# A change to a kernel

A Trainium2 kernel in Tile for eight cores. Each change is traced through the code before it is run; then its result is given, and at the end why.

## The inputs

From the reference program:

~~~python
kernel_name = 'mk_seq_preln_d2_jaxref_r4_504046'
~~~

The reference program's inputs, by name, type and shape, before any split over the cores:

~~~text
L0_attn_y_all: bfloat16 [4, 2048, 256]
L0_attn_Wq: bfloat16 [64, 256]
L0_attn_bq: bfloat16 [64]
L0_attn_Wk: bfloat16 [64, 256]
L0_attn_bk: bfloat16 [64]
L0_attn_Wv: bfloat16 [64, 256]
L0_attn_bv: bfloat16 [64]
L0_attn_Wo: bfloat16 [256, 64]
L0_attn_bo: bfloat16 [256]
L0_ffn_weight: bfloat16 [256, 256]
L0_ffn_bias: bfloat16 [256]
L1_attn_W_Q: bfloat16 [256, 256]
L1_attn_W_K: bfloat16 [256, 256]
L1_attn_W_V: bfloat16 [256, 256]
L1_attn_W_O: bfloat16 [256, 256]
L1_ffn_W_r: bfloat16 [256, 256]
L1_ffn_W_k: bfloat16 [256, 256]
L1_ffn_W_v: bfloat16 [256, 256]
L1_ffn_mu_r: bfloat16 [256]
L1_ffn_mu_k: bfloat16 [256]
~~~

## The kernel

This version passes the check below.

~~~python
import heapq
from contextlib import ExitStack
import ml_dtypes
import numpy as np
from concourse import bass, mybir
from concourse.libnrt import ArmIdentity, get_dma_mask_from_physical
BF = mybir.dt.bfloat16
F32 = mybir.dt.float32
ALU = mybir.AluOpType
AF = mybir.ActivationFunctionType
AX = mybir.AxisListType
TS = [256] * 8
NCH = len(TS)
BASE = [sum(TS[:i]) for i in range(NCH)]
KBS = [(c, o) for c in range(NCH) for o in range(TS[c] // 128)]
FAST = 6
BIG = 76.0
LSTAG = [0, 8000, 8000, 8000, 8000, 8000, 8000, 8000]
FDEF = [4, 5, 5, 6, 6, 6, 7, 7]
def run(streams):
    done, started, heap, seq = {}, {}, [], 0
    pend = dict(streams)
    while pend or heap:
        for nm in list(pend):
            fn, deps, dt = pend[nm]
            if all((d[2:] in started) if d.startswith("s:") else (d in done) for d in deps):
                t0 = max([0] + [started[d[2:]] if d.startswith("s:") else done[d] for d in deps]) + dt
                started[nm] = t0
                heapq.heappush(heap, (t0, seq, nm, fn()))
                seq += 1
                del pend[nm]
        t, _, nm, g = heapq.heappop(heap)
        try:
            dt = next(g)
            heapq.heappush(heap, (t + dt, seq, nm, g))
            seq += 1
        except StopIteration:
            done[nm] = t
def input_shard_spec():
    return {
        "L0_attn_y_all": (("core_a", "core_b"), None, None),
        "L1_attn_W_Q": ("hbm", None),
        "L1_attn_W_K": ("hbm", None),
        "L1_attn_W_V": ("hbm", None),
    }
def _tables():
    bf = ml_dtypes.bfloat16
    t = {}
    p = np.arange(128)
    t["ident"] = np.eye(128, dtype=np.float32).astype(bf)
    for L in sorted(set(TS)):
        o = L // 2
        mk = np.zeros((2, 128, L // 128, o), np.float32)
        mq = np.zeros((2, o // 128, 128, L), np.float32)
        for h in range(2):
            kpos = np.concatenate([h * o + np.arange(o), (1 - h) * o + np.arange(o)])
            qpos = h * o + np.arange(o)
            ok = kpos[:, None] <= qpos[None, :]
            mk[h] = np.where(ok, 0.0, -1e30).reshape(L // 128, 128, o).transpose(1, 0, 2)
            mq[h] = np.where(ok.T, 0.0, -1e30).reshape(o // 128, 128, L)
        t[f"mk{L}"] = mk.astype(bf)
        t[f"mq{L}"] = mq.astype(bf)
    t["negk"] = np.where(p[:, None] <= p[None, :], 0.0, -1e30).astype(bf)
    t["negtri"] = np.tile(np.where(p[None, :] <= p[:, None], 0.0, -1e30), (1, 4)).astype(bf)
    theta = (1.0 / np.float32(10000.0) ** (np.arange(0, 16, 2, dtype=np.float32) / np.float32(16))).astype(np.float32)
    ang = np.outer(np.arange(2048, dtype=np.float32), theta).astype(np.float32)
    ang = np.concatenate([ang, ang], -1)
    co = np.tile(np.cos(ang).astype(np.float32).T, (8, 1)).reshape(128, NCH, 1, TS[0])
    si = np.tile(np.sin(ang).astype(np.float32).T, (8, 1)).reshape(128, NCH, 1, TS[0])
    t["cs"] = np.concatenate([co, si], 2).reshape(128, NCH, 2 * TS[0]).astype(bf)
    sel = np.zeros((128, 68), np.float32)
    hm = np.zeros((128, 4), np.float32)
    for r in range(128):
        hm[r, (r % 64) // 16] = 1
        if r < 64:
            sel[r, 64 + r // 16] = 1
        else:
            sel[r, (r - 64) // 16] = 1
    t["sel1"] = sel.astype(bf)
    t["hm"] = hm
    sel0 = np.zeros((65, 65), np.float32)
    sel0[:64, 64] = 1
    t["sel0"] = sel0.astype(bf)
    oh = np.zeros((128, 8, 512), np.float32)
    for j in range(4):
        oh[64 + j, j, :] = 1
        oh[j, 4 + j, :] = 1
    t["oh"] = oh.astype(bf)
    return t
def kernel(tc, ins, outs):
    nc = tc.nc
    dve, act, pool, pe, sp = nc.vector, nc.scalar, nc.gpsimd, nc.tensor, nc.sync
    EP = mybir.EngineType.Pool
    ES = mybir.EngineType.SP
    out = outs[0]
    a0 = {k[len("L0_attn_"):]: v for k, v in ins.items() if k.startswith("L0_attn_")}
    f0 = {k[len("L0_ffn_"):]: v for k, v in ins.items() if k.startswith("L0_ffn_")}
    a1 = {k[len("L1_attn_"):]: v for k, v in ins.items() if k.startswith("L1_attn_")}
    f1 = {k[len("L1_ffn_"):]: v for k, v in ins.items() if k.startswith("L1_ffn_")}
    tabs = {k: nc.inline_tensor(np.ascontiguousarray(v), name="tab_" + k) for k, v in _tables().items()}
    inv = {}
    for k in range(128):
        a = ArmIdentity(k, n=128)
        inv[a.logical] = a.pa
    with ExitStack() as es:
        cp = es.enter_context(tc.sbuf_pool(name="const", bufs=1))
        wp = es.enter_context(tc.sbuf_pool(name="work", bufs=2))
        w1 = es.enter_context(tc.sbuf_pool(name="work1", bufs=2))
        pw = es.enter_context(tc.sbuf_pool(name="pexp", bufs=4))
        dp = es.enter_context(tc.tile_pool(name="dram", bufs=1, space=bass.MemoryType.DRAM))
        psS = es.enter_context(tc.psum_pool(name="psS", bufs=2))
        psA = es.enter_context(tc.psum_pool(name="psA", bufs=1))
        psL = es.enter_context(tc.psum_pool(name="psL", bufs=2))
        psP = es.enter_context(tc.psum_pool(name="psP", bufs=1))
        def ct(shape, dt, name):
            return cp.tile(shape, dt, name=name)
        def psum(stream):
            pl = psL if stream == "L" else psP
            def mm():
                return pl.tile([128, 512], F32, name="mm" + stream, tag="mm")
            def mmb():
                return pl.tile([128, 1024], BF, name="mmb" + stream, tag="mm")
            return mm, mmb
        def scratch(stream, nf, nb_):
            pf = es.enter_context(tc.sbuf_pool(name="f" + stream, bufs=nf))
            pb = es.enter_context(tc.sbuf_pool(name="b" + stream, bufs=nb_))
            def tf(n, name):
                return pf.tile([128, 512], F32, name=name + stream, tag="f")[:, 0:n]
            def tb(n, name):
                return pb.tile([128, 512], BF, name=name + stream, tag="b")[:, 0:n]
            return tf, tb
        mmL, mmbL = psum("L")
        mmP, mmbP = psum("P")
        tfL, tbL = scratch("L", 4, 6)
        tfP, tbP = scratch("P", 1, 10)
        tfF, tbF = scratch("F", 2, 4)
        h_sp = sp.partition_id() % 2
        y = a0["y_all"]
        xin = [ct([128, TS[c] // 128, 256], BF, f"xin{c}") for c in range(NCH)]
        def load_x(c):
            o = TS[c] // 2
            nb = o // 128
            sp.dma_start(out=xin[c][:, 0:nb, :],
                         in_=y[0, bass.ds(h_sp * o + BASE[c], o), :].rearrange("(i p) d -> p i d", p=128))
            sp.dma_start(out=xin[c][:, nb:2 * nb, :],
                         in_=y[0, bass.ds(h_sp * (-o) + (BASE[c] + o), o), :].rearrange("(i p) d -> p i d", p=128))
        def ldw(name, shape, src, e, dt=BF):
            t_ = ct(shape, dt, "raw_" + name)
            e.dma_start(out=t_[:], in_=src)
            return t_
        def wfull(w):
            return w[:, :].rearrange("(i p) d -> p i d", p=128)
        load_x(0)
        warm = ct([1, 2], F32, "warm")
        dve.memset(warm[:], 0.0)
        act.activation(warm[:], warm[:], AF.Exp)
        wkq = ct([128, 256], BF, "raw_kq")
        act.dma_start(out=wkq[0:64, :], in_=a0["Wk"][:, :])
        act.dma_start(out=wkq[64:128, :], in_=a0["Wq"][:, :])
        ident = ldw("ident", [128, 128], tabs["ident"][:, :], act)
        wv0 = ldw("v0", [64, 256], a0["Wv"][:, :], act)
        wo0 = ldw("o0", [128, 2, 64], a0["Wo"][:, :].rearrange("(i p) d -> p i d", p=128), act)
        bk0b = ldw("bk0", [64, 1], a0["bk"].rearrange("(p o) -> p o", o=1), pool)
        bq0b = ldw("bq0", [64, 1], a0["bq"].rearrange("(p o) -> p o", o=1), pool)
        bv0b = ldw("bv0", [64, 1], a0["bv"].rearrange("(p o) -> p o", o=1), pool)
        bo0b = ct([65, 256], BF, "bo0b")
        pool.dma_start(out=bo0b[64:65, :], in_=a0["bo"].rearrange("(o d) -> o d", o=1))
        f0w = ldw("f0w", [128, 2, 256], wfull(f0["weight"]), pool)
        biasW = ct([128, 256], BF, "biasW")
        dve.memset(biasW[:], 0.0)
        pool.dma_start(out=biasW[0:1, :], in_=f0["bias"].rearrange("(o d) -> o d", o=1))
        MQ = ct([128, 256], BF, "MQ")
        MK = {}
        for L in sorted(set(TS)):
            MK[L] = ct([128, L // 128, L // 2], BF, f"MK{L}")
        def load_mk(L):
            sp.dma_start(out=MK[L][:], in_=tabs[f"mk{L}"][bass.ds(h_sp, 1), :, :, :].rearrange("o p j q -> p (o j) q"))
        sp.dma_start(out=MQ[:], in_=tabs["mq256"][bass.ds(h_sp, 1), 0, :, :].rearrange("o p k -> p (o k)"))
        load_mk(256)
        load_x(1)
        sel0 = ldw("sel0", [65, 65], tabs["sel0"][:, :], sp)
        w1k = ldw("w1k", [128, 256], a1["W_K"][:, :], sp)
        w1q = ldw("w1q", [128, 256], a1["W_Q"][:, :], sp)
        w1v = ldw("w1v", [128, 256], a1["W_V"][:, :], sp)
        hm = ldw("hm", [128, 4], tabs["hm"][:, :], sp, F32)
        CS = ct([128, NCH, 2 * TS[0]], BF, "CS")
        sp.dma_start(out=CS[:, 0:2, :], in_=tabs["cs"][:, 0:2, :])
        KZ = [ct([128, 8, TS[c]], BF, f"KZ{c}") for c in range(NCH)]
        sp.dma_start(out=KZ[0][:], in_=tabs["oh"][:, :, 0:TS[0]])
        negtri = ldw("negtri", [128, 512], tabs["negtri"][:, :], sp)
        negk = ldw("negk", [128, 128], tabs["negk"][:, :], sp)
        sel1 = ldw("sel1", [128, 68], tabs["sel1"][:, :], sp)
        sp.dma_start(out=KZ[1][:], in_=tabs["oh"][:, :, 0:TS[1]])
        load_x(2)
        sp.dma_start(out=CS[:, 2:NCH, :], in_=tabs["cs"][:, 2:NCH, :])
        w1o = ldw("w1o", [128, 2, 256], wfull(a1["W_O"]), sp)
        wr = ldw("wr", [128, 2, 256], wfull(f1["W_r"]), sp)
        wk = ldw("wk", [128, 2, 256], wfull(f1["W_k"]), sp)
        wv = ldw("wv", [128, 2, 256], wfull(f1["W_v"]), sp)
        mub = ct([128, 2, 2], BF, "mub")
        sp.dma_start(out=mub[:, 0, :], in_=f1["mu_r"].rearrange("(k p) -> p k", p=128), allow_slow_non_contiguous=True)
        sp.dma_start(out=mub[:, 1, :], in_=f1["mu_k"].rearrange("(k p) -> p k", p=128), allow_slow_non_contiguous=True)
        for c in range(2, NCH):
            sp.dma_start(out=KZ[c][:], in_=tabs["oh"][:, :, 0:TS[c]])
        for c in range(3, NCH):
            load_x(c)
        KT0 = [ct([65, TS[c]], BF, f"KT0_{c}") for c in range(NCH)]
        QT0 = [ct([65, TS[c] // 2], BF, f"QT0_{c}") for c in range(NCH)]
        V0 = [ct([128, TS[c] // 128, 65], BF, f"V0_{c}") for c in range(NCH)]
        VA = [ct([128, TS[c] // 128, 8, 17], BF, f"VA{c}") for c in range(NCH)]
        QG0 = [ct([68, TS[c]], BF, f"QG0_{c}") for c in range(NCH)]
        QG1 = [ct([128, TS[c]], BF, f"QG1_{c}") for c in range(NCH)]
        XT = [ct([128, 2, 2, TS[c] // 2], BF, f"XT{c}") for c in range(NCH)]
        XH = [ct([128, 256], F32, f"XH{c}") for c in range(NCH)]
        X2 = [ct([128, TS[c] // 256, 256], F32, f"X2_{c}") for c in range(NCH)]
        CT = [ct([128, TS[c] + 1], BF, f"CT{c}") for c in range(NCH)]
        RC = [ct([128, 2, max(TS[c] // 2 + 1, 129)], BF, f"RC{c}") for c in range(NCH)]
        SBG = [c >= NCH - 2 for c in range(NCH)]
        GB = [ct([128, 8, TS[c]], BF, f"GB{c}") if SBG[c] else dp.tile([8, 128, TS[c]], BF, name=f"GB{c}") for c in range(NCH)]
        SUM1 = ct([128, NCH, 2, 16], F32, "SUM1")
        dve.memset(SUM1[:], 1.0)
        SUM0 = ct([128, NCH, 2], F32, "SUM0")
        dve.memset(SUM0[:], 1.0)
        km0 = [ct([65, 1], F32, f"km0_{c}") for c in range(NCH)]
        km1 = [ct([68, 1], F32, f"km1_{c}") for c in range(NCH)]
        ones128 = ct([128, 128], BF, "ones128")
        nhalf = ct([128, 4], F32, "nhalf")
        dve.memset(ones128[:], 1.0)
        dve.memset(nhalf[:], -0.5)
        Wo0 = ct([65, 257], BF, "Wo0")
        bvp = ct([64, 65], BF, "bvp")
        mn0 = ct([128, 65], BF, "mn0")
        mxn = ct([128, 68], BF, "mxn")
        dve.memset(Wo0[0:64, 256:257], 0.0)
        dve.memset(Wo0[64:65, 256:257], 1.0)
        dve.memset(bvp[:], 0.0)
        dve.memset(mn0[:], 0.0)
        dve.memset(mxn[:], 0.0)
        def init_chunk(e, c):
            e.memset(KT0[c][64:65, :], 1.0)
            e.memset(V0[c][:, :, 64:65], 1.0)
            e.memset(VA[c][:, :, :, 16:17], 1.0)
            e.memset(QG1[c][0:64, :], 0.0)
        init_chunk(dve, 0)
        for c in range(NCH):
            dve.memset(XH[c][:], 0.0)
        dve.memset(CT[0][:, 0:1], 0.0)
        bk0 = ct([64, 1], F32, "bk0")
        bq0 = ct([64, 1], F32, "bq0")
        bq8 = ct([64, 1], F32, "bq8")
        def tr(outap, inap):
            n = inap.shape[0]
            pe.transpose(outap, inap, ident[0:n, 0:n])
        K20 = float(2 ** 20 + 1)
        MAG = float(1.5 * 2 ** 14)
        Wkq = ct([128, 2, 128], BF, "Wkq")
        Wv0 = ct([128, 2, 64], BF, "Wv0")
        Wf0 = ct([128, 2, 256], BF, "Wf0")
        def prep_l0():
            act.copy(bk0[:], bk0b[:])
            act.copy(bq0[:], bq0b[:])
            act.activation(bq8[:], bq0b[:], AF.Copy, scale=0.125)
            ps = mmbL()
            for k in range(2):
                tr(ps[:, k * 128:(k + 1) * 128], wkq[:, k * 128:(k + 1) * 128])
            for k in range(2):
                tr(ps[:, 256 + k * 64:256 + (k + 1) * 64], wv0[:, k * 128:(k + 1) * 128])
            for k in range(2):
                tr(ps[0:64, 512 + k * 128:512 + (k + 1) * 128], wo0[:, k, :])
            act.copy(Wkq[:].rearrange("p k d -> p (k d)"), ps[:, 0:256])
            act.copy(Wv0[:].rearrange("p k d -> p (k d)"), ps[:, 256:384])
            act.copy(Wo0[0:64, 0:256], ps[0:64, 512:768])
        def prep_l0b():
            act.copy(bvp[:, 64:65], bv0b[:])
            ps = mmL()
            pe.matmul(ps[0:65, 0:256], bvp[:], Wo0[0:64, 0:256], start=True, stop=True)
            dve.tensor_tensor(Wo0[64:65, 0:256], ps[64:65, 0:256], bo0b[64:65, :], ALU.add)
            src = f0w[:].rearrange("p i d -> p (i d)")
            q0 = tfL(512, "q0")
            q1 = tfL(512, "q1")
            q2 = tfL(512, "q2")
            fo = tbL(512, "fo")
            act.activation(q0, src, AF.Copy, scale=K20)
            dve.tensor_tensor(q1, q0, src, ALU.subtract)
            dve.tensor_tensor(q2, q0, q1, ALU.subtract)
            dve.tensor_scalar(fo, q2, MAG, MAG, ALU.add, ALU.subtract)
            ps = mmbL()
            for k in range(2):
                for i in range(2):
                    tr(ps[:, k * 256 + i * 128:k * 256 + (i + 1) * 128], fo[:, i * 256 + k * 128:i * 256 + (k + 1) * 128])
            dve.tensor_scalar(Wf0[:].rearrange("p k d -> p (k d)"), ps[:, 0:512], 448.0, -448.0, ALU.min, ALU.max)
        W1 = {}
        def prep_qkv():
            for nm, raw, sc in (("k", w1k, 1.0), ("q", w1q, 0.25), ("v", w1v, 1.0)):
                ps = mmbP()
                for k in range(2):
                    tr(ps[:, k * 128:(k + 1) * 128], raw[:, k * 128:(k + 1) * 128])
                W = ct([128, 2, 128], BF, "W1" + nm)
                act.activation(W[:].rearrange("p k d -> p (k d)"), ps[:, 0:256], AF.Copy, scale=sc)
                W1[nm] = W
                if nm != "v":
                    R = ct([128, 2, 128], BF, "W1r" + nm)
                    s4 = ps[:, 0:256].rearrange("p (kh t d) -> p kh t d", t=2, d=8)
                    d4 = R[:].rearrange("p k (h t d) -> p (k h) t d", t=2, d=8)
                    act.activation(d4[:, :, 0, :], s4[:, :, 1, :], AF.Copy, scale=-sc)
                    act.activation(d4[:, :, 1, :], s4[:, :, 0, :], AF.Copy, scale=sc)
                    W1[nm + "r"] = R
        def tr_full(raw):
            ps = mmbP()
            for k in range(2):
                for i in range(2):
                    tr(ps[:, k * 256 + i * 128:k * 256 + (i + 1) * 128], raw[:, i, k * 128:(k + 1) * 128])
            return ps
        WF = {}
        mu = ct([128, 2, 2], F32, "mu")
        omu = ct([128, 2, 2], F32, "omu")
        def prep_f():
            pool.tensor_copy(mu[:], mub[:])
            pool.tensor_scalar(omu[:], mu[:], -1.0, 1.0, ALU.mult, ALU.add)
            ps = tr_full(w1o)
            WOT = ct([128, 2, 256], BF, "WOT")
            act.copy(WOT[:].rearrange("p k d -> p (k d)"), ps[:, 0:512])
            WF["o"] = WOT
            for nm, raw, mi in (("r", wr, 0), ("k", wk, 1)):
                ps = tr_full(raw)
                A = ct([128, 2, 256], BF, "WA" + nm)
                B = ct([128, 2, 256], BF, "WB" + nm)
                for k in range(2):
                    act.activation(A[:, k, :], ps[:, k * 256:(k + 1) * 256], AF.Copy, scale=mu[:, mi, k:k + 1])
                    act.activation(B[:, k, :], ps[:, k * 256:(k + 1) * 256], AF.Copy, scale=omu[:, mi, k:k + 1])
                WF[nm + "A"], WF[nm + "B"] = A, B
            ps = tr_full(wv)
            Wv_ = ct([128, 2, 256], BF, "WvT")
            act.activation(Wv_[:].rearrange("p k d -> p (k d)"), ps[:, 0:512], AF.Copy, scale=0.5)
            WF["v"] = Wv_
        def LN(src, n, tag, engs, odt=BF):
            st = wp.tile([128, n, 6], F32, name=f"st_{tag}{n}")
            mv = wp.tile([128, n, 2], F32, name=f"mv_{tag}{n}")
            rs = wp.tile([128, n], F32, name=f"rs_{tag}{n}")
            o = tfL(512, "ln_" + tag) if odt == F32 else w1.tile([128, n * 256], BF, name=f"ln_{tag}{n}")
            o = o[:, 0:n * 256].rearrange("p (i d) -> p i d", d=256)
            for i in range(n):
                dve.bn_stats(st[:, i, :], src[:, i, :])
                dve.bn_aggr(mv[:, i, :], st[:, i, :])
            pool.tensor_scalar(rs[:], mv[:, :, 1], 1e-5, None, ALU.add)
            pool.tensor_tensor(rs[:], rs[:], nhalf[:, 0:n], ALU.pow)
            if "g" in engs or "a" in engs:
                nb = wp.tile([128, n], F32, name=f"nb_{tag}{n}")
                dve.scalar_tensor_tensor(nb[:], mv[:, :, 0], -1.0, rs[:], ALU.mult, ALU.mult)
            for i in range(n):
                if engs[i] == "v":
                    dve.tensor_scalar(o[:, i, :], src[:, i, :], mv[:, i, 0:1], rs[:, i:i + 1], ALU.subtract, ALU.mult)
                elif engs[i] == "g":
                    pool.tensor_scalar(o[:, i, :], src[:, i, :], rs[:, i:i + 1], nb[:, i:i + 1], ALU.mult, ALU.add)
                else:
                    act.activation(o[:, i, :], src[:, i, :], AF.Identity, bias=nb[:, i:i + 1], scale=rs[:, i:i + 1])
            return o
        def transp(src, n, ps):
            for i in range(n):
                for k in range(2):
                    tr(ps[:, (k * n + i) * 128:(k * n + i + 1) * 128], src[:, i, k * 128:(k + 1) * 128])
        def emit_main(coll):
            semi = [0]
            def newsem():
                semi[0] += 1
                return coll.sems[semi[0] - 1]
            def rank_of(arm):
                return arm.logical % 8
            def target(arm, r):
                return inv[arm.logical - arm.logical % 8 + r]
            def send(arm, dst_rank, dst_ap, src_ap, sem):
                pa = target(arm, dst_rank)
                mask = get_dma_mask_from_physical(arm.pa.phys, pa.phys)
                coll.remote_dma(dst_ap, src_ap, remote_sem=sem, pid=pa.pnc, routing_id=pa.rid, dma_engine_mask=mask)
                return bin(mask).count("1")
            lastF = []
            xhs = [newsem() for _ in range(NCH)]
            def L0(c):
                T = TS[c]
                O = T // 2
                nb = T // 128
                no = O // 128
                fast = c < FAST
                x = xin[c]
                xn = LN(x, nb, "a", "va" if fast else "vv")
                yield 2500 if nb == 2 else 4000
                ps = mmbL()
                transp(xn, nb, ps)
                xT = w1.tile([128, 2, T], BF, name=f"xT0_{T}")
                dve.tensor_copy(xT[:].rearrange("p k t -> p (k t)"), ps[:, 0:2 * T])
                yield 1000
                pa = mmL()
                for k in range(2):
                    pe.matmul(pa[0:64, 0:T], Wkq[:, k, 0:64], xT[:, k, :], start=k == 0, stop=k == 1, skip_group_check=True)
                for k in range(2):
                    pe.matmul(pa[0:64, T:T + O], Wkq[:, k, 64:128], xT[:, k, 0:O], start=False, stop=k == 1, skip_group_check=True)
                for i in range(nb):
                    for k in range(2):
                        pe.matmul(pa[:, T + O + i * 64:T + O + (i + 1) * 64], xT[:, k, i * 128:(i + 1) * 128], Wv0[:, k, :],
                                  start=False, stop=(k == 1), skip_group_check=True)
                vsrc = pa[:, T + O:T + O + nb * 64].rearrange("p (i d) -> p i d", d=64)
                if fast:
                    act.activation(KT0[c][0:64, :], pa[0:64, 0:T], AF.Identity, bias=bk0[:])
                    act.activation(QT0[c][0:64, :], pa[0:64, T:T + O], AF.Identity, bias=bq8[:], scale=0.125)
                    act.copy(V0[c][:, :, 0:64], vsrc)
                else:
                    dve.tensor_scalar(KT0[c][0:64, :], pa[0:64, 0:T], bk0[:], None, ALU.add)
                    dve.tensor_scalar(QT0[c][0:64, :], pa[0:64, T:T + O], bq0[:], 0.125, ALU.add, ALU.mult)
                    dve.tensor_copy(V0[c][:, :, 0:64], vsrc)
                yield 1500
                sq = w1.tile([64, 384], BF, name="sq0")
                pool.tensor_tensor(sq[:, 0:T], KT0[c][0:64, :], KT0[c][0:64, :], ALU.mult)
                if c > 0:
                    pool.tensor_tensor(sq[:, T:T + O], QT0[c][0:64, :], QT0[c][0:64, :], ALU.mult)
                pn = mmL()
                pe.matmul(pn[0:65, 0:T], sel0[0:64, :], sq[:, 0:T], start=True, stop=True, skip_group_check=True)
                kl = wp.tile([65, 1], F32, name="kl0")
                if c == 0:
                    dve.reduce_max(km0[c][64:65, :], pn[64:65, 0:T], AX.X)
                    exact0(c, 0)
                else:
                    pe.matmul(pn[0:65, T:T + O], sel0[0:64, :], sq[:, T:T + O], start=False, stop=True, skip_group_check=True)
                    dve.reduce_max(kl[64:65, :], pn[64:65, 0:T], AX.X)
                    dve.tensor_tensor(km0[c][64:65, :], kl[64:65, :], km0[c - 1][64:65, :], ALU.max)
                    kb_ = wp.tile([65, 1], F32, name="kb0")
                    dve.tensor_scalar(kb_[64:65, :], km0[c][64:65, :], -1.0 / 16, BIG, ALU.mult, ALU.add)
                    dve.tensor_scalar(QT0[c][64:65, :], pn[64:65, T:T + O], -4.0, kb_[64:65, :], ALU.mult, ALU.add)
                yield 2000
                kbs = [kb for kb in KBS if kb[0] <= c]
                per = 512 // O
                av = mmL()
                for g0 in range(0, len(kbs), per):
                    grp = kbs[g0:g0 + per]
                    S = mmL()
                    for s, (cc, j) in enumerate(grp):
                        st = s == 0
                        if cc == c:
                            pe.matmul(S[:, s * O:(s + 1) * O], ident[:], MK[T][:, j, :], start=st, stop=False, skip_group_check=True)
                            st = False
                        pe.matmul(S[:, s * O:(s + 1) * O], KT0[cc][:, j * 128:(j + 1) * 128], QT0[c][:], start=st, stop=True,
                                  skip_group_check=True)
                    P = tbL(512, "P0")
                    act.activation(P[:, 0:len(grp) * O], S[:, 0:len(grp) * O], AF.Exp)
                    for s, (cc, j) in enumerate(grp):
                        pe.matmul(av[0:65, 0:O], V0[cc][:, j, :], P[:, s * O:(s + 1) * O],
                                  start=(g0 + s == 0), stop=(g0 + s == len(kbs) - 1))
                    yield 900 if g0 + per < len(kbs) else 1700
                cx = wp.tile([65, 256], BF, name="cx0")
                if fast:
                    act.copy(cx[:, 0:O], av[0:65, 0:O])
                else:
                    dve.tensor_copy(cx[:, 0:O], av[0:65, 0:O])
                x1 = w1.tile([128, no, 256], F32, name=f"x1_{no}")
                for i in range(no):
                    po = mmL()
                    pe.matmul(po[:, 0:257], cx[:, i * 128:(i + 1) * 128], Wo0[:], start=True, stop=True)
                    rc_ = wp.tile([128, 1], F32, name="rc0")
                    dve.reciprocal(rc_[:], po[:, 256:257])
                    dve.tensor_copy(SUM0[:, c, i:i + 1], po[:, 256:257])
                    dve.scalar_tensor_tensor(x1[:, i, :], po[:, 0:256], rc_[:], x[:, i, :], ALU.mult, ALU.add)
                yield 2000
                xf = LN(x1, no, "b", ("a" if fast else "v") * no, F32).rearrange("p i d -> p (i d)")
                W = no * 256
                yield 2500
                qd, xq = tfL(W, "qd"), tbL(W, "xq")
                dve.scalar_tensor_tensor(qd, xf, K20, xf, ALU.mult, ALU.subtract)
                dve.scalar_tensor_tensor(qd, xf, K20, qd, ALU.mult, ALU.subtract)
                dve.tensor_scalar(xq, qd, MAG, MAG, ALU.add, ALU.subtract)
                yield 1300 if no == 1 else 2000
                ps = mmbL()
                transp(xq.rearrange("p (i d) -> p i d", d=256), no, ps)
                xqT = tbL(2 * O, "xqT")
                dve.tensor_scalar(xqT, ps[:, 0:2 * O], 448.0, -448.0, ALU.min, ALU.max)
                yield 900
                pf = mmL()
                for i in range(no):
                    for k in range(2):
                        pe.matmul(pf[:, i * 256:(i + 1) * 256], xqT[:, k * O + i * 128:k * O + (i + 1) * 128], Wf0[:, k, :],
                                  start=(k == 0 and i == 0), stop=False, skip_group_check=True)
                    pe.matmul(pf[:, i * 256:(i + 1) * 256], ones128[:], biasW[:], start=False, stop=True, skip_group_check=True)
                dve.tensor_tensor(X2[c][:].rearrange("p i d -> p (i d)"), x1[:].rearrange("p i d -> p (i d)"), pf[:, 0:W], ALU.add)
                yield 1000
                xn2 = LN(X2[c], no, "c", ("a" if fast else "v") * no)
                yield 2300
                ps = mmbL()
                transp(xn2, no, ps)
                xs = tbL(2 * O, "xs")
                if fast:
                    act.copy(xs, ps[:, 0:2 * O])
                else:
                    dve.tensor_copy(xs, ps[:, 0:2 * O])
                yield 900
                xs3 = xs.rearrange("p (k t) -> p k t", k=2)
                sem = newsem()
                for arm in tc.SwitchCoreId([EP], n=128):
                    r = rank_of(arm)
                    h = r % 2
                    n = 0
                    for d in (r, r ^ 1):
                        n += send(arm, d, XT[c][:, h, :, :], xs3, sem)
                    coll.wait_inc(sem, n, acquire=[XT[c][:]], expected_ns=1500)
                    cc = c if h == 0 else c + 1
                    if cc < NCH:
                        send(arm, r ^ 1, XH[cc][0:1, :], X2[c][127:128, no - 1, :], xhs[cc])
                    if h == 1 or c > 0:
                        coll.wait_inc(xhs[c], 16, acquire=[XH[c][0:1, :]], expected_ns=1500)
                yield 2200
            def exact0(c, t):
                pe_ = mmL()
                pe.matmul(pe_[:, 0:256], ident[:], MQ[:], start=True, stop=False)
                pe.matmul(pe_[:, 0:256], QT0[c][0:64, 0:128], KT0[c][0:64, :], start=False, stop=True)
                m0_ = wp.tile([128, 1], F32, name="m0_")
                dve.tensor_reduce(mn0[:, 64:65], pe_[:, 0:256], AX.X, ALU.max, negate=True)
                pm_ = mmL()
                pe.matmul(pm_[0:65, 0:128], mn0[:], ident[:], start=True, stop=True)
                dve.tensor_copy(QT0[c][64:65, 0:128], pm_[64:65, 0:128])
            def P1(c):
                T = TS[c]
                xt = XT[c]
                psl = slice(BASE[c], BASE[c] + T)
                nb = T // 128
                fast = c < FAST
                def rope(a, b):
                    ps = mmP()
                    n = 0
                    for w, o in ((a, 0), (b, T)):
                        for k in range(2):
                            pe.matmul(ps[:, o:o + T], W1[w][:, k, :], xt[:, :, k, :], start=n == 0, stop=k == 1, skip_group_check=True)
                            n += 1
                    t = tbP(512, "t")
                    dve.tensor_tensor(t, ps[:], CS[:, c, :], ALU.mult)
                    return t[:, 0:T], t[:, T:2 * T]
                t1, t2 = rope("k", "kr")
                kr = tbP(T, "krot")
                dve.tensor_tensor(kr, t1, t2, ALU.add)
                yield 1500
                for j in range(4):
                    if c == 0:
                        dve.tensor_scalar(KZ[c][0:64, j, :], kr[0:64, :], hm[0:64, j:j + 1], None, ALU.mult)
                        if j < 3:
                            act.activation(KZ[c][64:128, 4 + j, :], kr[64:128, :], AF.Copy, scale=hm[64:128, j:j + 1])
                        else:
                            pool.tensor_scalar(KZ[c][64:128, 4 + j, :], kr[64:128, :], hm[64:128, j:j + 1], 1.0, ALU.mult, ALU.mult)
                    else:
                        sp.dma_start(out=KZ[c][16 * j:16 * j + 16, j, :], in_=kr[16 * j:16 * j + 16, :])
                        sp.dma_start(out=KZ[c][64 + 16 * j:64 + 16 * j + 16, 4 + j, :], in_=kr[64 + 16 * j:64 + 16 * j + 16, :])
                t1, t2 = rope("q", "qr")
                dve.tensor_tensor(QG0[c][0:64, :], t1[0:64, :], t2[0:64, :], ALU.add)
                dve.tensor_tensor(QG1[c][64:128, :], t1[64:128, :], t2[64:128, :], ALU.add)
                yield 1500
                pv = mmP()
                for i in range(nb):
                    sl, bi = (i * 128) // (T // 2), (i * 128) % (T // 2)
                    for k in range(2):
                        pe.matmul(pv[:, i * 128:(i + 1) * 128], xt[:, sl, k, bi:bi + 128], W1["v"][:, k, :],
                                  start=(i == 0 and k == 0), stop=k == 1, skip_group_check=True)
                vsrc = pv[:, 0:T].rearrange("p (i h d) -> p i h d", h=8, d=16)
                if fast:
                    act.copy(VA[c][:, :, :, 0:16], vsrc)
                else:
                    dve.tensor_copy(VA[c][:, :, :, 0:16], vsrc)
                yield 700
                ksq, qsq = tbP(T, "ksq"), tbP(T, "qsq")
                pool.tensor_tensor(ksq, kr, kr, ALU.mult)
                pk = mmP()
                pe.matmul(pk[0:68, 0:T], sel1[:], ksq, start=True, stop=True, skip_group_check=True)
                yield 600
                if c == 0:
                    dve.reduce_max(km1[c][:], pk[0:68, 0:T], AX.X)
                    yield 1500
                    for t in range(nb):
                        exact1(c, t)
                        yield 2500
                    return
                kl = wp.tile([68, 1], F32, name="kl1")
                dve.reduce_max(kl[:], pk[0:68, 0:T], AX.X)
                dve.tensor_tensor(km1[c][:], kl[:], km1[c - 1][:], ALU.max)
                kb_ = wp.tile([68, 1], F32, name="kb1")
                dve.tensor_scalar(kb_[:], km1[c][:], -1.0 / 8, BIG, ALU.mult, ALU.add)
                pool.tensor_tensor(qsq[0:64, :], QG0[c][0:64, :], QG0[c][0:64, :], ALU.mult)
                pool.tensor_tensor(qsq[64:128, :], QG1[c][64:128, :], QG1[c][64:128, :], ALU.mult)
                pe.matmul(pk[0:68, T:2 * T], sel1[:], qsq, start=False, stop=True, skip_group_check=True)
                if fast:
                    act.activation(QG0[c][64:68, :], pk[64:68, T:2 * T], AF.Identity, bias=kb_[64:68, :], scale=-2.0)
                else:
                    dve.tensor_scalar(QG0[c][64:68, :], pk[64:68, T:2 * T], -2.0, kb_[64:68, :], ALU.mult, ALU.add)
                dve.tensor_scalar(QG1[c][0:4, :], pk[0:4, T:2 * T], -2.0, kb_[0:4, :], ALU.mult, ALU.add)
                yield 2200
            def exact1(c, t):
                last = BASE[c] // 128 + t
                mx = None
                for kb in range(last + 1):
                    kc, ki = KBS[kb]
                    ko = ki * 128
                    S = psS.tile([128, 1024], F32, name="S")
                    for g in range(2):
                        if kb == last:
                            pe.matmul(S[:, g * 512:(g + 1) * 512], ident[:], negtri[:], start=True, stop=False, skip_group_check=True)
                        rows = slice(g * 64, g * 64 + 64)
                        Q = QG0[c] if g == 0 else QG1[c]
                        for j in range(4):
                            pe.matmul(S[:, g * 512 + j * 128:g * 512 + (j + 1) * 128], Q[rows, t * 128:(t + 1) * 128],
                                      KZ[kc][rows, g * 4 + j, ko:ko + 128],
                                      start=(kb != last and j == 0), stop=True, skip_group_check=True)
                    mb = wp.tile([128, 8], F32, name="mx")
                    dve.tensor_reduce(mb[:], S[:].rearrange("p (g k) -> p g k", k=128), AX.X, ALU.max)
                    if mx is None:
                        mx = mb
                    else:
                        m2 = wp.tile([128, 8], F32, name="mx2")
                        dve.tensor_tensor(m2[:], mx[:], mb[:], ALU.max)
                        mx = m2
                dve.tensor_scalar(mxn[:, 64:68], mx[:, 0:4], -1.0, None, ALU.mult)
                dve.tensor_scalar(mxn[:, 0:4], mx[:, 4:8], -1.0, None, ALU.mult)
                pm = mmP()
                pe.matmul(pm[0:68, 0:128], mxn[:], ident[:], start=True, stop=True)
                dve.tensor_copy(QG0[c][64:68, t * 128:(t + 1) * 128], pm[64:68, 0:128])
                dve.tensor_copy(QG1[c][0:4, t * 128:(t + 1) * 128], pm[0:4, 0:128])
            def A1(c):
                T = TS[c]
                nqb = T // 128
                b0 = BASE[c] // 128
                cb = w1.tile([128, nqb, 128], BF, name=f"cb{nqb}")
                nkb = b0 + nqb
                hp = 1024 // T
                hb = 512 // T
                def unit(av, kb, h0, ob, first):
                    r = kb - b0
                    off = 128 * r if r > 0 else 0
                    w = T - off
                    kc, ki = KBS[kb]
                    g = h0 // 4
                    rows = slice(0, 68) if g == 0 else slice(0, 128)
                    Q = QG0[c] if g == 0 else QG1[c]
                    S = psS.tile([128, 1024], F32, name="S")
                    for i in range(hp):
                        st = i % hb == 0
                        if r >= 0 and c == 0:
                            pe.matmul(S[:, i * T:i * T + 128], ident[:], negk[:], start=st, stop=False, skip_group_check=True)
                            st = False
                        pe.matmul(S[:, i * T:i * T + w], KZ[kc][rows, h0 + i, ki * 128:ki * 128 + 128], Q[rows, off:], start=st, stop=True,
                                  skip_group_check=True)
                    P = pw.tile([128, 1024], BF, name="P", tag="P")
                    P3 = P[:].rearrange("p (i q) -> p i q", i=hp)
                    act.activation(P3[:, :, 0:w], S[:].rearrange("p (i q) -> p i q", i=hp)[:, :, 0:w], AF.Exp)
                    if r >= 0 and c > 0:
                        pool.affine_select(P3[:, :, 0:128], P3[:, :, 0:128], pattern=[[0, hp], [1, 128]],
                                           compare_op=ALU.is_ge, fill=0.0, base=0, channel_multiplier=-1)
                    def avs():
                        for i in range(hp):
                            for qb in range(off // 128, nqb):
                                o = ob(h0 + i, qb)
                                pe.matmul(av[:, o:o + 17], P3[:, i, qb * 128 - off:(qb + 1) * 128 - off], VA[kc][:, ki, h0 + i, :],
                                          start=(first and i == 0 and qb == 0),
                                          stop=(kb == nkb - 1), skip_group_check=True)
                    avq.append(avs)
                    if len(avq) > 2:
                        avq.pop(0)()
                avq = []
                def finish(av, s):
                    while avq:
                        avq.pop(0)()
                    a4 = av[:].rearrange("p (b d) -> p b d", d=17)
                    dve.tensor_copy(SUM1[:, c, s, :], a4[:, :, 16])
                    rc_ = wp.tile([128, 16], F32, name="rc1")
                    dve.reciprocal(rc_[:], SUM1[:, c, s, :])
                    H = 4 if T == 512 else 8
                    dst = cb[:].rearrange("p q (g h d) -> p g q h d", h=H, d=16)[:, s if T == 512 else 0]
                    dve.tensor_tensor(dst, a4[:, :, 0:16].rearrange("p (q h) d -> p q h d", h=H),
                                      rc_[:].rearrange("p (q h o) -> p q h o", h=H, o=1).broadcast_to([128, 16 // H, H, 16]), ALU.mult)
                if T == 512:
                    for g in range(2):
                        av = psA.tile([128, 272], F32, name="av")
                        for kb in range(nkb):
                            for pr in range(2):
                                unit(av, kb, g * 4 + pr * 2, lambda h, qb: (qb * 4 + h % 4) * 17, kb == 0 and pr == 0)
                                yield 930
                        finish(av, g)
                else:
                    av = psA.tile([128, 272], F32, name="av")
                    for kb in range(nkb):
                        for g in range(2):
                            unit(av, kb, g * 4, lambda h, qb: (qb * 8 + h) * 17, kb == 0 and g == 0)
                            yield 930
                    finish(av, 0)
                ps = mmbP()
                for qb in range(nqb):
                    tr(ps[:, qb * 128:(qb + 1) * 128], cb[:, qb, :])
                if c > 0:
                    pool.tensor_copy(CT[c][:, 0:1], CT[c - 1][:, TS[c - 1]:TS[c - 1] + 1])
                dve.tensor_copy(CT[c][:, 1:T + 1], ps[:, 0:T])
                sem = newsem()
                O = T // 2
                for arm in tc.SwitchCoreId([EP], n=128):
                    r = rank_of(arm)
                    h = r % 2
                    n = 0
                    for s in range(2):
                        n += send(arm, r - h + s, RC[c][:, h, 0:O + 1], CT[c][:, s * O:s * O + O + 1], sem)
                    coll.wait_inc(sem, n, acquire=[RC[c][:]], expected_ns=1500)
                yield 100
            def F(c):
                T = TS[c]
                O = T // 2
                no = O // 128
                n3 = no + 1
                W = no * 256
                x3 = w1.tile([128, n3, 256], F32, name=f"x3_{n3}")
                po = mmP()
                for i in range(no):
                    for s in range(2):
                        m_ = pe.matmul(po[:, i * 256:(i + 1) * 256], RC[c][:, s, 1 + i * 128:1 + (i + 1) * 128], WF["o"][:, s, :],
                                  start=(i == 0 and s == 0), stop=s == 1, skip_group_check=True)
                        if lastF and i == 0 and s == 0:
                            tc.add_manual_dep(m_.ins, lastF[-1].ins.name,
                                              mybir.DependencyInfo(mybir.DependencyClass.NoSync, mybir.DependencyReason.DATA), reason="order")
                for s in range(2):
                    pe.matmul(po[:, W:W + 256], RC[c][:, s, 0:128], WF["o"][:, s, :], start=False, stop=s == 1, skip_group_check=True)
                dve.tensor_tensor(x3[:, 0:no, :].rearrange("p i d -> p (i d)"), po[:, 0:W], X2[c][:].rearrange("p i d -> p (i d)"), ALU.add)
                dve.tensor_tensor(x3[:, no, :], po[:, W:W + 256], XH[c][:], ALU.add)
                yield 1200
                xn = LN(x3, n3, "d", "v" * n3)
                yield 3300
                ps = mmbP()
                transp(xn, n3, ps)
                xt = wp.tile([128, 2, O + 1], BF, name=f"xt3_{O}")
                p4 = ps[:, 0:2 * n3 * 128].rearrange("p (k t) -> p k t", k=2)
                dve.tensor_copy(xt[:, :, 1:O + 1], p4[:, :, 0:O])
                dve.tensor_copy(xt[:, :, 0:1], p4[:, :, O:O + 1])
                yield 1200
                pk = mmP()
                for fb in range(2):
                    n = 0
                    for A, o in (("kA", 1), ("kB", 0)):
                        for k in range(2):
                            pe.matmul(pk[:, fb * O:(fb + 1) * O], WF[A][:, k, fb * 128:(fb + 1) * 128], xt[:, k, o:o + O],
                                      start=(fb == 0 and n == 0), stop=n == 3, skip_group_check=True)
                            n += 1
                pr = pk[:, 2 * O:2 * O + W]
                for i in range(no):
                    n = 0
                    for A, o in (("rA", 1), ("rB", 0)):
                        for k in range(2):
                            pe.matmul(pr[:, i * 256:(i + 1) * 256], xt[:, k, o + i * 128:o + (i + 1) * 128], WF[A][:, k, :],
                                      start=False, stop=n == 3, skip_group_check=True)
                            n += 1
                rk, k2 = tbF(2 * O, "rk"), tbF(2 * O, "k2")
                dve.tensor_scalar(rk, pk[:, 0:2 * O], 0.0, None, ALU.max)
                dve.tensor_tensor(k2, rk, rk, ALU.mult)
                yield 1600
                th, ot = tfF(W, "th"), tbF(W, "ot")
                act.activation(th, pr[:, 0:W], AF.Tanh, scale=0.5)
                yield 1000
                pv = mmP()
                for i in range(no):
                    for fb in range(2):
                        m_ = pe.matmul(pv[:, i * 256:(i + 1) * 256], k2[:, fb * O + i * 128:fb * O + (i + 1) * 128], WF["v"][:, fb, :],
                                  start=(i == 0 and fb == 0), stop=fb == 1, skip_group_check=True)
                lastF.append(m_)
                dve.scalar_tensor_tensor(th, th, 1.0, pv[:, 0:W], ALU.add, ALU.mult)
                dve.tensor_tensor(ot, th, x3[:, 0:no, :].rearrange("p i d -> p (i d)"), ALU.add)
                yield 1500
                sem = newsem()
                for arm in tc.SwitchCoreId([EP, ES], n=128):
                    r = rank_of(arm)
                    send(arm, 0, GB[c][:, r, :] if SBG[c] else GB[c][r], ot, sem)
                    if r == 0:
                        n = sum(bin(get_dma_mask_from_physical(target(arm, s).phys, arm.pa.phys)).count("1") for s in range(8))
                        coll.wait_inc(sem, n, acquire=[GB[c][:]], expected_ns=2500)
                        for b in range(4):
                            dst = out[b, BASE[c]:BASE[c] + T, :].rearrange("(h i p) d -> h p i d", h=2, p=128)
                            for hh in range(2):
                                if SBG[c]:
                                    if no == 1:
                                        if hh == 0:
                                            sp.dma_start(out=dst.rearrange("h p i d -> p (h i) d"), in_=GB[c][:, 2 * b:2 * b + 2, :])
                                    else:
                                        sp.dma_start(out=dst[hh], in_=GB[c][:, 2 * b + hh, :].rearrange("p (i d) -> p i d", d=256))
                                else:
                                    sp.dma_start(out=dst[hh], in_=GB[c][2 * b + hh].rearrange("p (i d) -> p i d", d=256))
            def once(fn):
                fn()
                yield 100
            def init_rest():
                for c in range(1, NCH):
                    init_chunk(dve, c)
            run(dict(
                [("W0", (lambda: once(prep_l0), [], 0)), ("W0b", (lambda: once(prep_l0b), ["W0"], 2000)),
                 ("W1", (lambda: once(prep_qkv), ["W0b"], 4000)), ("I", (lambda: once(init_rest), ["W0b"], 1000)),
                 ("WF", (lambda: once(prep_f), ["P0"], 0))]
                + [(f"L{c}", (lambda c=c: L0(c), [f"s:L{c - 1}"] if c else ["W0"], LSTAG[c])) for c in range(NCH)]
                + [(f"P{c}", (lambda c=c: P1(c), [f"L{c}", "W1"], 0)) for c in range(NCH)]
                + [(f"A{c}", (lambda c=c: A1(c), [f"P{c}"] + ([f"A{c - 1}"] if c else []), 300)) for c in range(NCH)]
                + [(f"F{c}", (lambda c=c: F(c), [f"A{c}", "WF"] + ([f"F{c - 1}"] if c else []) + ([f"s:A{FDEF[c]}"] if FDEF[c] > c else []), 2500)) for c in range(NCH)]))
        shared = [t_[:] for t_ in XT + XH + RC + GB]
        with tc.collective(replica_groups=[list(range(8))], sems=4 * NCH, shared_outs=shared) as coll:
            emit_main(coll)
~~~

## The check

Each version is built for the chip and then run in the instruction-level simulator with its race detector on. The run must end, and the outputs must be finite and agree with the reference within bounds. A version can fail by a data race, a semaphore race, a deadlock, NaN or inf, wrong values, a read of memory that it has not written, or a refusal by the build. The simulator fills memory that was never written with NaN and refuses most reads of bytes that still belong to an earlier tile. Tile gives a tile its slot at its first write; tiles of one tag take their slots in the order in which the code first writes them, while other ready work may be reordered; a deadlock over slots is found when the kernel is built.

## Change 1, to the kernel above

~~~diff
--- before.py
+++ after.py
@@ -106,9 +106,9 @@
         cp = es.enter_context(tc.sbuf_pool(name="const", bufs=1))
         wp = es.enter_context(tc.sbuf_pool(name="work", bufs=2))
         w1 = es.enter_context(tc.sbuf_pool(name="work1", bufs=2))
-        pw = es.enter_context(tc.sbuf_pool(name="pexp", bufs=4))
+        pw = es.enter_context(tc.sbuf_pool(name="pexp", bufs=8))
         dp = es.enter_context(tc.tile_pool(name="dram", bufs=1, space=bass.MemoryType.DRAM))
-        psS = es.enter_context(tc.psum_pool(name="psS", bufs=2))
+        psS = es.enter_context(tc.psum_pool(name="psS", bufs=4))
         psA = es.enter_context(tc.psum_pool(name="psA", bufs=1))
         psL = es.enter_context(tc.psum_pool(name="psL", bufs=2))
         psP = es.enter_context(tc.psum_pool(name="psP", bufs=1))
@@ -390,14 +390,14 @@
                 dve.tensor_copy(xT[:].rearrange("p k t -> p (k t)"), ps[:, 0:2 * T])
                 yield 1000
                 pa = mmL()
-                for k in range(2):
-                    pe.matmul(pa[0:64, 0:T], Wkq[:, k, 0:64], xT[:, k, :], start=k == 0, stop=k == 1, skip_group_check=True)
-                for k in range(2):
-                    pe.matmul(pa[0:64, T:T + O], Wkq[:, k, 64:128], xT[:, k, 0:O], start=False, stop=k == 1, skip_group_check=True)
                 for i in range(nb):
                     for k in range(2):
                         pe.matmul(pa[:, T + O + i * 64:T + O + (i + 1) * 64], xT[:, k, i * 128:(i + 1) * 128], Wv0[:, k, :],
-                                  start=False, stop=(k == 1), skip_group_check=True)
+                                  start=(i == 0 and k == 0), stop=(k == 1), skip_group_check=True)
+                for k in range(2):
+                    pe.matmul(pa[0:64, 0:T], Wkq[:, k, 0:64], xT[:, k, :], start=False, stop=k == 1, skip_group_check=True)
+                for k in range(2):
+                    pe.matmul(pa[0:64, T:T + O], Wkq[:, k, 64:128], xT[:, k, 0:O], start=False, stop=k == 1, skip_group_check=True)
                 vsrc = pa[:, T + O:T + O + nb * 64].rearrange("p (i d) -> p i d", d=64)
                 if fast:
                     act.activation(KT0[c][0:64, :], pa[0:64, 0:T], AF.Identity, bias=bk0[:])
@@ -592,18 +592,18 @@
                 for kb in range(last + 1):
                     kc, ki = KBS[kb]
                     ko = ki * 128
-                    S = psS.tile([128, 1024], F32, name="S")
+                    mb = wp.tile([128, 8], F32, name="mx")
                     for g in range(2):
+                        S = psS.tile([128, 512], F32, name="S")
                         if kb == last:
-                            pe.matmul(S[:, g * 512:(g + 1) * 512], ident[:], negtri[:], start=True, stop=False, skip_group_check=True)
+                            pe.matmul(S[:], ident[:], negtri[:], start=True, stop=False, skip_group_check=True)
                         rows = slice(g * 64, g * 64 + 64)
                         Q = QG0[c] if g == 0 else QG1[c]
                         for j in range(4):
-                            pe.matmul(S[:, g * 512 + j * 128:g * 512 + (j + 1) * 128], Q[rows, t * 128:(t + 1) * 128],
+                            pe.matmul(S[:, j * 128:(j + 1) * 128], Q[rows, t * 128:(t + 1) * 128],
                                       KZ[kc][rows, g * 4 + j, ko:ko + 128],
                                       start=(kb != last and j == 0), stop=True, skip_group_check=True)
-                    mb = wp.tile([128, 8], F32, name="mx")
-                    dve.tensor_reduce(mb[:], S[:].rearrange("p (g k) -> p g k", k=128), AX.X, ALU.max)
+                        dve.tensor_reduce(mb[:, g * 4:g * 4 + 4], S[:].rearrange("p (g k) -> p g k", k=128), AX.X, ALU.max)
                     if mx is None:
                         mx = mb
                     else:
@@ -622,7 +622,7 @@
                 b0 = BASE[c] // 128
                 cb = w1.tile([128, nqb, 128], BF, name=f"cb{nqb}")
                 nkb = b0 + nqb
-                hp = 1024 // T
+                hp = 512 // T
                 hb = 512 // T
                 def unit(av, kb, h0, ob, first):
                     r = kb - b0
@@ -632,7 +632,7 @@
                     g = h0 // 4
                     rows = slice(0, 68) if g == 0 else slice(0, 128)
                     Q = QG0[c] if g == 0 else QG1[c]
-                    S = psS.tile([128, 1024], F32, name="S")
+                    S = psS.tile([128, 512], F32, name="S")
                     for i in range(hp):
                         st = i % hb == 0
                         if r >= 0 and c == 0:
@@ -640,7 +640,7 @@
                             st = False
                         pe.matmul(S[:, i * T:i * T + w], KZ[kc][rows, h0 + i, ki * 128:ki * 128 + 128], Q[rows, off:], start=st, stop=True,
                                   skip_group_check=True)
-                    P = pw.tile([128, 1024], BF, name="P", tag="P")
+                    P = pw.tile([128, 512], BF, name="P", tag="P")
                     P3 = P[:].rearrange("p (i q) -> p i q", i=hp)
                     act.activation(P3[:, :, 0:w], S[:].rearrange("p (i q) -> p i q", i=hp)[:, :, 0:w], AF.Exp)
                     if r >= 0 and c > 0:
@@ -654,7 +654,7 @@
                                           start=(first and i == 0 and qb == 0),
                                           stop=(kb == nkb - 1), skip_group_check=True)
                     avq.append(avs)
-                    if len(avq) > 2:
+                    if len(avq) > 4:
                         avq.pop(0)()
                 avq = []
                 def finish(av, s):
@@ -679,9 +679,9 @@
                 else:
                     av = psA.tile([128, 272], F32, name="av")
                     for kb in range(nkb):
-                        for g in range(2):
-                            unit(av, kb, g * 4, lambda h, qb: (qb * 8 + h) * 17, kb == 0 and g == 0)
-                            yield 930
+                        for g in range(8 // hp):
+                            unit(av, kb, g * hp, lambda h, qb: (qb * 8 + h) * 17, kb == 0 and g == 0)
+                            yield 480
                     finish(av, 0)
                 ps = mmbP()
                 for qb in range(nqb):
~~~

### Trace

**1. Hunks in order.**
- Pools: `pexp` bufs 4 to 8, `psS` bufs 4 instead of 2.
- `L0`: in the `pa` bank, the V matmuls move ahead of the K and Q matmuls, and the only `start` moves to V's first one.
- `exact1`: `S` becomes [128,512], one per `g`; `mb` is created earlier and filled by two half reductions.
- `A1`: `hp = 512 // T`; `S` and `P` become 512 wide.
- `A1`: the `avq` threshold goes from 2 to 4.
- `A1`: the T=256 loop becomes `range(8 // hp)` with `g * hp`, and yields 480.

**2. Space.** All entries of `TS` are 256. `P` was 4 × 1024 × 2 = 8192 bytes per partition and is now 8 × 512 × 2 = 8192. `S` was 2 slots of 4096 bytes (two banks each) and is now 4 slots of 2048, one bank each. PSUM is therefore psS 4 + psA 1 (272 × 4 = 1088 bytes, padded to a bank) + psL 2 + psP 1 = 8 banks, exactly what exists. Both creators of `S` changed: `exact1` and `unit` each say `psS.tile([128, 512], F32, name="S")`. No 1024-wide user of the tag is left to enlarge the slot.

**3. `pa` in `L0`.** With T=256, O=128, nb=2, V occupies columns 384..511 on 128 partitions, K columns 0..255 and Q columns 256..383 on partitions 0..63. Do K and Q, now with `start=False`, meet stale bits? The Trainium skill's PSUM page says a first matmul clears the written-bits of the whole 2 KiB bank over the quadrants it writes.
- V i=0 k=0 has `start=(i == 0 and k == 0)` and M=128, so all four quadrants are cleared; columns 384..447 are then set.
- V i=0 k=1 adds. V i=1 k=0 finds columns 448..511 clear and overwrites; k=1 adds.
- K k=0 finds columns 0..255 clear and overwrites; k=1 adds. Q does the same at 256..383.

No second `start` in this bank follows to wipe a partial sum. In the earlier order the `start` matmul covered only partitions 0..63, so V's upper quadrants leaned on older bits; the new order does not need that. All operands start at SBUF partition 0 with K=128, so no differing row tiles appear. The readers of `pa` follow all the writes in program order, and Tile serializes same-bank pairs of two engines. K, Q and V therefore come out right.

**4. `exact1`, c=0.** t=0: last=0, one trip of kb.
- g=0: a fresh `S`; `pe.matmul(S[:], ident[:], negtri[:], start=True...)` sets 512 columns. Four matmuls on rows 0..63 then add at 0, 128, 256, 384, with `start=(kb != last and j == 0)` False.
- The reduction views `S` as [128,4,128] and writes `mb[:, 0:4]`.
- g=1: another `S`, rows 64..127, written to `mb[:, 4:8]`.

t=1: last=1. At kb=0 there is no mask, j=0 starts and clears the bank, and j=1..3 overwrite clear columns. kb=1 repeats the masked pattern.

Is any part of `mb` read unwritten? Both halves are written before `mx = mb` is used by `m2` or by the `mxn` writes. Column order is preserved: head g*4+j sits at `mb` column g*4+j, and `mxn[:, 64:68]` takes `mx[:, 0:4]` as before.

Slots of tag `mx`: 2. For t=1, mb0 and mb1 live together and `m2` has its own tag. mb0 of t=1 reuses the slot of t=0, whose last readers are the `mxn` writes, and these depend on nothing later. That fits. A DVE reduction from PSUM with an fp32 SBUF output is legal; it has one PSUM input.

**5. `unit` index arithmetic.** hp=2, hb=2. The loop `for g in range(8 // hp)` gives g=0..3 and h0=0,2,4,6. Inside, `g = h0 // 4` gives 0,0,1,1, a separate local name. Heads 0..3 use `QG0` rows 0..67 and heads 4..7 use `QG1` rows 0..127; no pair straddles the boundary. `KZ[kc][rows, h0 + i, ...]` covers 0..7 once each.

Start flags: `st = i % hb == 0` is true for i=0 only.
- c=0, kb=0 (r=0, w=256): the mask at columns 0..127 starts; QK adds there and overwrites 128..255. At i=1 the mask overwrites 256..383, then QK adds there and overwrites 384..511.
- c=0, kb=1 (r=1, off=128, w=128): columns 0..127 and 256..383 are written; the Exp reads `[:, :, 0:w]`, precisely those.
- c=4, kb=3 (r=-5): w=256, both head blocks are full and there is no mask.
- c=7, kb=15 (r=1): w=128; `affine_select` on `P3[:, :, 0:128]` with pattern `[[0, hp], [1, 128]]` has hp=2, matching the view. Pool touches only SBUF.

No column is read without having been written.

**6. `av` accumulation.** Does the single `start` still come first in its bank? `first` is `kb == 0 and g == 0`, now h0=0 alone, with i=0 and qb=0. `avq` pops from the front, so that matmul is the first issued to `av`. It writes 128 partitions, clearing the bank. Columns (qb*8+h)*17 run to 15*17+16 = 271, inside 272. Every (qb, h) is touched at kb=0, where off=0, and finds its bit clear. At the last kb only qb=1 is added, as causality asks.

**7. `avq` depth and `P` slots.** `avs` closes over `P3`, `kb`, `kc`, `ki`, `off` and `h0`, all locals of one `unit` call, so delay does not rebind them. At unit 5 the list holds 5 and pops unit 1; at most 5 `P` tiles await their readers, against 8 slots. Unit 9 reuses the slot of unit 1, whose reader was emitted at unit 5, so no slot cycle forms. For c=0 there are 2 × 4 = 8 units: four pop in the loop and `while avq` in `finish` drains four before `SUM1` reads `av`. At c=7, 64 units drain the same way. The next `S` waits for the Exp four units back, which needs only `P` slots already accounted for.

**8. Emission order.** A kb step costs 4 × 480 = 1920 instead of 2 × 930 = 1860. The L and P streams do not wait on A, so only A and F shift, by at most 72 × 60 = 4320 units. Could that close a cycle on the single psP slot? A holds its psP tile for transposes fed by `cb`. P1's late use of `pk` needs `qsq`, `kb_` and `QG`. F's late use of `pr` needs only tanh into `tfF`. None of these needs a later psP tile. Semaphores number 8 for `xhs` plus 8 each for L, A and F = 32 = `4 * NCH`, numbered alike on all cores. Sends and wait counts are unchanged.

**9. Weighing.** No fault survives. The riskiest change is the moved `start` in `pa`; it closes on `start=(i == 0 and k == 0)` over 128 partitions, before K and Q touch the bank. Next is the deeper `avq`, closed by `bufs=8` against five live tiles. A remaining risk is scheduling under the shifted A and F order, where nothing printed shows a cycle. The forecast is a pass.

Verdict before the run: it passes the check (chance of passing: 93 in 100).

### Result

The version passed the check.

## Why change 1 passed

A near version read memory that it had not written, or went out of bounds:

~~~text
concourse.bass_interp.WorkerFailure: Worker process crashed during simulation: 1 (exit code 1), 2 (exit code 1), 3 (exit code 1), 4 (exit code 1), 6 (exit code 1), 7 (exit code 1), 8 (exit code 1)
Worker 1 raised RuntimeError: Attempt to read data for psum tensor mmL_3709 (id: 104) accessed memory that's potentially conflicting with
- mmL_2352 (line 120, id: 71)
(The other workers' errors are in this exception's `raised`, and on stderr.)
~~~

From that version to this one:

~~~diff
--- before.py
+++ after.py
@@ -391,12 +391,12 @@
                 yield 1000
                 pa = mmL()
-                for k in range(2):
-                    pe.matmul(pa[0:64, 0:T], Wkq[:, k, 0:64], xT[:, k, :], start=k == 0, stop=k == 1, skip_group_check=True)
-                for k in range(2):
-                    pe.matmul(pa[0:64, T:T + O], Wkq[:, k, 64:128], xT[:, k, 0:O], start=False, stop=k == 1, skip_group_check=True)
                 for i in range(nb):
                     for k in range(2):
                         pe.matmul(pa[:, T + O + i * 64:T + O + (i + 1) * 64], xT[:, k, i * 128:(i + 1) * 128], Wv0[:, k, :],
-                                  start=False, stop=(k == 1), skip_group_check=True)
+                                  start=(i == 0 and k == 0), stop=(k == 1), skip_group_check=True)
+                for k in range(2):
+                    pe.matmul(pa[0:64, 0:T], Wkq[:, k, 0:64], xT[:, k, :], start=False, stop=k == 1, skip_group_check=True)
+                for k in range(2):
+                    pe.matmul(pa[0:64, T:T + O], Wkq[:, k, 64:128], xT[:, k, 0:O], start=False, stop=k == 1, skip_group_check=True)
                 vsrc = pa[:, T + O:T + O + nb * 64].rearrange("p (i d) -> p i d", d=64)
                 if fast:
~~~

The place most likely to break was `pa` in `L0`: one bank holding K and Q on partitions 0 to 63 and V on all 128. The deciding rule comes from the Trainium skill's PSUM page: a starting matmul clears written-bits only over the quadrants it writes, across the whole 2 KiB bank, and a matmul without start adds wherever a bit is set.

In the near version the only start sat on `pa[0:64, 0:T]`. No matmul of this tile cleared partitions 64 to 127, yet V wrote columns 384 to 511 there with `start=False`. Where an earlier tile of the slot had left bits set, V's first matmul added to that tile's data. The message agrees: a read for `mmL_3709` met bytes of `mmL_2352`. The message names no instruction, but the two versions differ only in this order, and V's upper quadrants are the only part of `pa` that accumulated without a clear.

Now `start=(i == 0 and k == 0)` stands on V's first matmul, which covers all four quadrants. K and Q follow without start, find clear bits, overwrite once and then add.

The kernel before the change has the same weak order. Likely the earlier users of its slot left those bits clear, for example a full-height bf16 transpose, which clears the bank and sets none. No printed line guarantees that.

On a chip. No chip run of this version is shown, and a pass in the simulator leaves that open.

The trace in hindsight. The forecast was right. Step 3 decided it: it saw that V's upper quadrants "leaned on older bits" in the old order and closed the doubt on the 128-partition start. It did not call the old order a fault.

Step 4 is false in "mb0 of t=1 reuses the slot of t=0": tag `mx` has two slots, and that tile is only the second of its name. The third, `mb` of t=1 at kb=1, is the first that must reuse a slot. The step's conclusion survives, because the t=0 tile is finished with by the `mxn` writes.

Step 8 left the slot-cycle question on an incomplete argument; the passing build settles it for this version.

To carry over. When matmuls of different heights share a PSUM bank under one start, check that the starting matmul is issued first and covers every 32-partition quadrant that the later ones write. Otherwise the result depends on what the slot's earlier tile left.
